# A change to a kernel

A Trainium2 kernel in raw Bass. Each change is traced through the code before it is run; then its result is given, and at the end why.

## The inputs

From the reference program:

~~~python
kernel_name = 'mk_gnn_resnorm_d2_gnn_r8_6e7853'
~~~

The reference program's inputs, by name, type and shape:

~~~text
x: float32 [6250, 128]
src: int32 [200000]
dst: int32 [200000]
edge_attr_32: float32 [200000, 32]
edge_weight: float32 [200000]
node_vec: float32 [6250]
L0_gnn_time_w: float32 [32]
L0_gnn_time_b: float32 [32]
L0_gnn_Wx: float32 [128, 128]
L0_gnn_bx: float32 [128]
L0_gnn_Wq: float32 [128, 128]
L0_gnn_bq: float32 [128]
L0_gnn_Wk: float32 [128, 128]
L0_gnn_bk: float32 [128]
L0_gnn_Wv: float32 [128, 128]
L0_gnn_bv: float32 [128]
L0_gnn_We: float32 [128, 64]
L0_gnn_W_ac: float32 [128, 128]
L0_gnn_b_ac: float32 [128]
L1_gnn_We1: float32 [256, 128]
L1_gnn_be1: float32 [128]
L1_gnn_We2: float32 [128, 128]
L1_gnn_be2: float32 [128]
L1_gnn_Wn1: float32 [256, 128]
L1_gnn_bn1: float32 [128]
L1_gnn_Wn2: float32 [128, 128]
L1_gnn_bn2: float32 [128]
~~~

## The kernel

This version passes the check below. Parts that the changes do not touch are left out, as marked.

~~~python
from contextlib import ExitStack
from math import pi
import concourse.bass as bass
from concourse import mybir
F32 = mybir.dt.float32
BF16 = mybir.dt.bfloat16
I32 = mybir.dt.int32
ALU = mybir.AluOpType
ACT = mybir.ActivationFunctionType
AX_X = mybir.AxisListType.X
P = 128
D = 128
FE = 32
J = 8
CH = P * J
HALF = CH // 2
W = 80
SLOTS = 7
G = 512
GB = G // P
ROW = 1 + D
A2 = 2 * FE + 1
NEVER = -1.0e30
LOW = -1.0e20
ROUND = 1.5 * 2.0**23
EPS = 1.0e-5
GAMMA = 0.1
def gnn_kernel(nc, x, src, dst, edge_attr, edge_weight, node_vec, time_w, time_b, Wx, bx, Wq, bq, Wk, bk,
               Wv, bv, We, W_ac, b_ac, We1, be1, We2, be2, Wn1, bn1, Wn2, bn2, out):
    N = x.shape[0]
    E = src.shape[0]
    NCH = -(-E // CH)
    LAST = E - CH
    DUP = NCH * CH - E
    SKIP = DUP // P
    TURNS = NCH // SLOTS
    NG = -(-(N + W) // G)
    NP = NG * G
    BLOCKS = NP // P
    FULL, REST = N // P, N % P
    ROUNDS = -(-N // W)
    SCALE = float(D) ** -0.5
    assert NCH % SLOTS == 0 and TURNS > 1 and REST and FULL // GB == NG - 1
    h_table = nc.dram_tensor("h_table", [NP, ROW], F32)
    qk_table = nc.dram_tensor("qk_table", [P, 2, NP], F32)
    hT_dram = nc.dram_tensor("hT_dram", [P, NP], F32)
    p_table = nc.dram_tensor("p_table", [NP, D], F32)
    r_table = nc.dram_tensor("r_table", [NP, D], F32)
    den_dram = nc.dram_tensor("den_dram", [2, NP], F32)
    start_dram = nc.dram_tensor("start_dram", [2, NCH], F32)
    with ExitStack() as whole:
        def sb(name, shape, dt=F32, ctx=whole):
            return ctx.enter_context(nc.sbuf_tensor(name, shape, dt))
        def sem(name, ctx=whole):
            return ctx.enter_context(nc.semaphore(name))
        def val(eng, v):
            return v if isinstance(v, int) else eng.snap(v)
        def again(eng, s, v):
            if not isinstance(v, int) or v > 0:
                eng.wait_ge(s, v)
# ... lines 61 to 67 stand in the diff
        wvT = sb("wvT", [P, D])
        we_bvT = sb("we_bvT", [A2, D])
        aT = sb("aT", [P, D])
        bac_c = sb("bac_c", [P, 1])
        tw_b = sb("tw_b", [P, FE])
        tb_b = sb("tb_b", [P, FE])
        acc = sb("acc", [P, 2, NP])
        eps_c = sb("eps_c", [P, 1])
        passed = sem("passed")
        early = whole.enter_context(ExitStack())
        early_sems = []
        def early_sem(name):
            early_sems.append(sem(name, early))
            return early_sems[-1]
        def col(v):
            return v.rearrange("(p o) -> p o", o=1)
        def row(v):
            return v.rearrange("(o d) -> o d", o=1)
        def place(e, g, unit):
            return g * unit if isinstance(g, int) else e.snap(g * unit, min_val=0, max_val=(NG - 1) * unit)
        PEEL = 5
        assert (NG - PEEL) % 2 == 0 and NG > PEEL + 2
        def pipelined(e, *stages):
            most = max(lag for lag, _ in stages)
            assert most + 2 <= PEEL
            def apart(t):
                for lag, stage in stages:
                    if 0 <= t - lag < NG:
                        stage(t - lag, (t - lag) % 2)
            for t in range(PEEL):
                apart(t)
            with e.Fori(0, (NG - PEEL) // 2 - 1) as m:
                for t in (PEEL, PEEL + 1):
                    for lag, stage in stages:
                        stage(m * 2 + (t - lag), (t - lag) % 2)
            for t in range(NG - 2, NG + most):
                apart(t)
        hT = sb("hT", [P, NP])
        layer0 = whole.enter_context(ExitStack())
        tops_so_far = sb("tops_so_far", [P, NP], ctx=layer0)
        wqT = sb("wqT", [P, D], ctx=layer0)
        wk = sb("wk", [P, D], ctx=layer0)
        we_bk = sb("we_bk", [P, A2], ctx=layer0)
        bq_c = sb("bq_c", [P, 1], ctx=layer0)
        with ExitStack() as ctx:
            xg = [sb(f"xg{k}", [P, GB, D], ctx=ctx) for k in range(2)]
# ... lines 114 to 121 left out
            tw_raw = sb("tw_raw", [P, FE], ctx=ctx)
            tb_raw = sb("tb_raw", [P, FE], ctx=ctx)
# ... lines 124 to 136 left out
            ps = [ctx.enter_context(nc.psum_tensor(f"psA{k}", [P, 512], F32)) for k in range(8)]
# ... lines 138 to 158 left out
            steps = ctx.enter_context(ExitStack())
            block = steps.enter_context(nc.Block())
# ... lines 161 to 190 left out
            def _(e):
# ... lines 192 to 196 left out
                e.affine_select(out=ident[:, :], in_=ident[:, :], compare_op=ALU.not_equal, fill=1.0, base=0,
                                pattern=[[-1, P]], channel_multiplier=1).then_inc(consts, 1)
                e.iota(iota_row[:, :], pattern=[[1, W]], base=0, channel_multiplier=0,
# ... lines 200 to 203 left out
            def _(e):
# ... lines 205 to 234 left out
                e.transpose(p_w2[0:2 * FE, 0:P], we_bk[:, 0:2 * FE], ident[:, :]).then_inc(w_turned, 1)
            @block.scalar
            def _(e):
# ... lines 238 to 241 left out
                e.dma_start(we_bk[:, 0:2 * FE], We).then_inc(loads, 16)
                with nc.allow_non_contiguous_dma(reason="bias columns, 128 numbers each"):
                    e.dma_start(we_bk[:, 2 * FE:A2], col(bk)).then_inc(loads, 16)
# ... lines 245 to 247 left out
                e.dma_start(tb_raw[:, :], time_b.partition_broadcast(P)).then_inc(loads, 16)
                e.dma_start(we_bvT[2 * FE:A2, :], row(bv)).then_inc(loads, 16)
                e.wait_ge(w_turned, 1)
                e.activation(wxT[:, :], p_w[:, 0:P], ACT.Copy).then_inc(w_copied, 1)
                e.activation(nv_cols[:, :], p_w[:, P:P + BLOCKS], ACT.Copy).then_inc(w_copied, 1)
                e.wait_ge(first_in, FIRST)
                def copy_x(g, k):
                    again(e, rows_full, val(e, g - 1))
                    e.wait_ge(xT_full, val(e, g + 1))
                    e.sem_inc(passed, 1)
                    e.activation(xT[k][:, :], p_xT[k][:, :], ACT.Copy).then_inc(xT_done, 1)
                def copy_h(g, k):
                    at = place(e, g, G)
                    e.wait_ge(hT_full, val(e, g + 1))
                    e.sem_inc(passed, 1)
                    e.activation(hT[:, bass.ds(at, G)], p_hT[k][:, :], ACT.Identity, bias=bx_c[:, 0:1]).then_inc(hT_done, 1)
                def store(g, k):
                    at, seen = val(e, g * G), val(e, g + 1)
                    e.wait_ge(rows_done, seen)
                    e.sem_inc(passed, 1)
                    e.dma_start(h_table[bass.ds(at, G), :].rearrange("(b p) d -> p b d", p=P), h_rows[k][:, :, :]).then_inc(h_out[k], 16)
                pipelined(e, (0, copy_x), (1, copy_h), (2, store))
                e.wait_ge(h_out[0], 16 * (NG - NG // 2))
                e.wait_ge(h_out[1], 16 * (NG // 2))
            @block.vector
            def _(e):
                e.memset(eps_c[:, :], EPS)
                e.wait_ge(dst_in, 32)
                for k, op in enumerate((ALU.min, ALU.max)):
                    e.tensor_reduce(ends_a[:, k, :], dst_a[:, :, :], AX_X, op).then_inc(ends_done, 1)
                    e.tensor_reduce(ends_z[:, k:k + 1], dst_z[:, :], AX_X, op).then_inc(ends_done, 1)
                def copy_rows(g, k):
                    blk = place(e, g, GB)
                    again(e, h_out[k], val(e, (g - k) * 8))
                    e.tensor_copy(h_rows[k][:, :, 0:1], nv_cols[:, bass.ds(blk, GB)].rearrange("p (b o) -> p b o", o=1))
                    e.wait_ge(rows_full, val(e, g + 1))
                    e.tensor_tensor(h_rows[k][:, :, 1:ROW], p_rows[k][:, :].rearrange("p (b d) -> p b d", d=D),
                                    bx_b[:, :].unsqueeze(1).broadcast_to([P, GB, D]), ALU.add).then_inc(rows_done, 1)
                e.wait_ge(w_copied, 2)
                pipelined(e, (1, copy_rows))
                e.wait_ge(w_turned, 2)
                e.tensor_copy(wqT[:, :], p_w[:, 0:P])
                e.tensor_copy(wvT[:, :], p_w[:, P:2 * P])
                e.tensor_copy(we_bvT[0:2 * FE, :], p_w2[0:2 * FE, 0:P])
                e.tensor_tensor(dT[:, :], p_w[:, 2 * P:3 * P], wac[:, :], ALU.subtract).then_inc(w_copied, 1)
                e.wait_ge(w_copied, 3)
                e.scalar_tensor_tensor(out=aT[:, :], in0=ident[:, :], scalar=-GAMMA, in1=dT[:, :], op0=ALU.mult, op1=ALU.add)
# ... lines 295 to 301 stand in the diff
                e.wait_ge(ends_done, 5)
                e.tensor_reduce(span_m[:, :], span_r[:, :], AX_X, ALU.max).then_inc(ends_done, 1)
                e.wait_ge(ends_done, 6)
                e.tensor_copy(span_i[:, :], span_m[:, :]).then_inc(ends_done, 1)
            steps.close()
        moved = sem("moved")
        back_in = sem("back_in")
        def move_windows():
            with ExitStack() as ctx:
                block = ctx.enter_context(nc.Block())
                @block.vector
                def _(e):
                    e.tensor_scalar(start_b[:, :], start_b[:, :], float(W), float(N), ALU.add, ALU.min).then_inc(moved, 1)
                    e.wait_ge(moved, 1)
                    e.tensor_copy(start_i[:, :], start_b[0:1, :]).then_inc(moved, 1)
                    e.wait_ge(moved, 2)
                    e.sem_clear(moved)
        def pick(e, index):
            return e.value_load(start_i[0:1, bass.ds(index, 1)], min_val=0, max_val=N)
        def shift(c, k):
            return c[0] + (c[1] + k) // SLOTS, (c[1] + k) % SLOTS
        def number(c):
            return c[0] * SLOTS + c[1]
        def is_last(c):
            return isinstance(c[0], int) and number(c) == NCH - 1
        def is_first(c):
            return isinstance(c[0], int) and number(c) == 0
        def gathered(c, r):
            skipped = 16 * SKIP if c[1] == SLOTS - 1 else 0
            return c[0] * (16 * J) + r * (TURNS * 16 * J - skipped) + (16 * J - (skipped if is_last(c) else 0))
        def chunks(e, run, apart_first=None):
            for u in range(SLOTS):
                (apart_first or run)((0, u))
            with e.Fori(1, TURNS - 1) as i:
                for u in range(SLOTS):
                    run((i, u))
            for u in range(SLOTS):
                run((TURNS - 1, u))
        with ExitStack() as ctx:
            he = [sb(f"he{k}", [P, J, ROW], ctx=ctx) for k in range(SLOTS)]
            rest = [sb(f"rest{k}", [P, J // 2, A2, 2], ctx=ctx) for k in range(SLOTS)]
            src_i = [sb(f"src_i{k}", [P, J], I32, ctx=ctx) for k in range(SLOTS)]
            dst_c = [sb(f"dst_c{k}", [P, J], I32, ctx=ctx) for k in range(SLOTS)]
            when = [sb(f"when{k}", [P, J], ctx=ctx) for k in range(SLOTS)]
            feat = [sb(f"feat{k}", [P, J, FE], ctx=ctx) for k in range(SLOTS)]
            qk_win = [sb(f"qk_win{k}", [P, W], ctx=ctx) for k in range(SLOTS)]
            qk_two = [sb(f"qk_two{k}", [P, 2, W], ctx=ctx) for k in range(SLOTS)]
            top_d = [sb(f"top_d{k}", [W + 1, 2, W], ctx=ctx) for k in range(SLOTS)]
# ... lines 350 to 356 stand in the diff
            heT1 = sb("heT1", [P, CH], ctx=ctx)
            heT2 = sb("heT2", [P, HALF], ctx=ctx)
            score = sb("score", [P, J, W], ctx=ctx)
            top_j = sb("top_j", [P, W], ctx=ctx)
            top_n = sb("top_n", [W, 1], ctx=ctx)
            top = sb("top", [P, W], ctx=ctx)
            rise = sb("rise", [P, W], ctx=ctx)
            fade = sb("fade", [P, W], ctx=ctx)
            prob = sb("prob", [P, J, W], ctx=ctx)
            qT = [sb(f"qT{k}", [P, G], ctx=ctx) for k in range(2)]
            qk = [sb(f"qk{k}", [P, 2, G], ctx=ctx) for k in range(2)]
            p_turn = [ctx.enter_context(nc.psum_tensor(f"p_turn{k}", [P, 512], F32)) for k in range(4)]
# ... lines 369 to 375 stand in the diff
            win_in = [early_sem(f"win_in{k}") for k in range(SLOTS)]
            rows_in = [sem(f"rows_in{k}") for k in range(SLOTS)]
            q_full = early_sem("q_full")
            q_done = early_sem("q_done")
            k1_full = early_sem("k1_full")
            k1_done = early_sem("k1_done")
            k2_full = early_sem("k2_full")
            k2_done = early_sem("k2_done")
            qk_out = [early_sem(f"qk_out{k}") for k in range(2)]
            gap_done = sem("gap_done")
            dist_done = sem("dist_done")
            turns_w_done = sem("turns_w_done")
            turns_done = sem("turns_done")
            turns_r_done = sem("turns_r_done")
            phase_done = sem("phase_done")
            he_done = sem("he_done")
            in_win_done = sem("in_win0_done")
            other_done = sem("other_done")
            turn_full = [sem(f"turn_full{q}") for q in range(3)]
            turn_done = [sem(f"turn_done{q}") for q in range(3)]
            score_full = [sem(f"score_full{h}") for h in range(2)]
            masked = [sem(f"masked{h}") for h in range(2)]
            top_j_done = sem("top_j_done")
            topT_full = sem("topT_full")
            top_n_done = sem("top_n_done")
            top_d_done = sem("top_d_done")
            top_full = sem("top_full")
            top_done = sem("top_done")
            rise_done = sem("rise_done")
            level_done = sem("level_done")
            below_done = sem("below_done")
            fade_done = sem("fade_done")
            prob_done = sem("prob_done")
            kept_top = sem("kept_top")
            faded = sem("faded")
            sum_full = sem("sum_full")
# ... lines 412 to 417 stand in the diff
                @block.gpsimd
                def _(e):
                    for k in range(SLOTS):
                        e.memset(rest[k][:, :, A2 - 1:A2, :], 1.0).then_inc(ready, 1)
                    for k in range(2):
                        e.memset(qk[k][:, 1, :], 0.0).then_inc(ready, 1)
                @block.vector
                def _(e):
                    e.memset(p_sum[:, :, :], 0.0).then_inc(ready, 1)
                    for k in range(SLOTS):
                        e.memset(qk_two[k][:, :, :], 0.0).then_inc(ready, 1)
                        e.memset(top_d[k][:, :, :], 0.0).then_inc(ready, 1)
            def layer0_round(r):
                at_first = isinstance(r, int)
                base = r * TURNS
                with ExitStack() as c2:
                    block = c2.enter_context(nc.Block())
                    def count(c):
                        return (c[0] + base) * SLOTS + c[1]
                    @block.sync
                    def _(e):
                        def store_qk(g, k):
                            at, seen = val(e, g * G), val(e, g + 1)
                            e.wait_ge(k1_done, seen)
                            e.wait_ge(k2_done, seen)
                            e.sem_inc(passed, 1)
                            e.dma_start(qk_table[:, :, bass.ds(at, G)], qk[k][:, :, :]).then_inc(qk_out[k], 16)
                        def load_window(c):
                            u = c[1]
                            start = pick(e, number(c))
                            e.dma_start(qk_win[u][:, :], qk_table[:, 0, bass.ds(start, W)]).then_inc(win_in[u], 16)
                            for k in range(2):
                                e.dma_start(qk_two[u][k:P:2, k, :], qk_table[0:2 * FE, 1, bass.ds(start, W)]).then_inc(win_in[u], 16)
                            e.dma_start(top_d[u][W:W + 1, :, :], qk_table[2 * FE:A2, 1, bass.ds(start, W)].unsqueeze(1).broadcast_to([1, 2, W])).then_inc(win_in[u], 16)
                        def load_edges(c):
                            i, u = c
                            at = LAST if is_last(c) else val(e, number(c) * CH)
                            by_p = "(j p) -> p j" if is_last(c) else "(p j) -> p j"
                            again(e, sum_full, val(e, count(c) - SLOTS + 1))
                            e.sem_inc(passed, 1)
                            with nc.allow_non_contiguous_dma(reason="order of the last chunk's edges"):
                                e.dma_start(src_i[u][:, :], src[bass.ds(at, CH)].rearrange(by_p, j=J)).then_inc(loaded[u], 16)
                                e.dma_start(when[u][:, :], edge_weight[bass.ds(at, CH)].rearrange(by_p, j=J)).then_inc(loaded[u], 16)
                                e.dma_start(feat[u][:, :, :], edge_attr[bass.ds(at, CH), :].rearrange("(j p) f -> p j f" if is_last(c) else "(p j) f -> p j f", j=J)).then_inc(loaded[u], 16)
                                e.dma_start(dst_c[u][:, :], dst[bass.ds(at, CH)].rearrange(by_p, j=J)).then_inc(loaded[u], 16)
                        def load(c):
# ... lines 464 to 493 left out
                    def _(e):
                        def turn(c):
# ... lines 496 to 500 left out
                            for k in range(J // 2):
                                mm = e.transpose(p_turn[2][:, k * P:(k + 1) * P], rest[u][:, k, 0:2 * FE, :].rearrange("p f q -> p (f q)"), ident[:, :])
                            mm.then_inc(turn_full[2], 1)
                            for h in range(2):
                                again(e, turn_done[h], n0)
                                for k in range(4):
                                    mm = e.transpose(p_turn[h][:, k * P:(k + 1) * P], he[u][:, 4 * h + k, 1:ROW], ident[:, :])
# ... lines 508 to 531 left out
                        def sums(c):
# ... lines 533 to 536 left out
                            for j in range(J):
                                e.matmul(p_sum[:, 0, :], he[u][:, j, 1:ROW], prob[:, j, :], start=(j == 0), stop=(j == J - 1))
                            for j in range(J):
                                mm = e.matmul(p_sum[0:A2, 1, :], rest[u][:, j // 2, :, j % 2], prob[:, j, :], start=(j == 0), stop=(j == J - 1))
# ... lines 541 to 548 left out
                            if not is_last(c):
                                scores(shift(c, 1))
                        def make_q(g, k):
                            at = place(e, g, G)
                            again(e, q_done, val(e, g - 1))
                            e.matmul(p_turn[k][:, :], wqT[:, :], hT[:, bass.ds(at, G)], start=True, stop=True).then_inc(q_full, 1)
                        def make_qk(g, k):
                            before = val(e, g)
                            e.wait_ge(q_done, val(e, g + 1))
                            again(e, k1_done, before)
                            e.matmul(p_turn[2][:, :], wk[:, :], qT[k][:, :], start=True, stop=True).then_inc(k1_full, 1)
                            again(e, k2_done, before)
                            e.matmul(p_turn[3][0:A2, :], we_bk[:, :], qT[k][:, :], start=True, stop=True).then_inc(k2_full, 1)
                        e.wait_ge(ready, READY)
                        if at_first:
                            pipelined(e, (0, make_q), (1, make_qk))
                            e.wait_ge(k1_done, NG)
                            e.wait_ge(k2_done, NG)
                        turn((0, 0))
                        scores((0, 0))
                        chunks(e, step)
                        sums((TURNS - 1, SLOTS - 1))
                    @block.scalar
                    def _(e):
                        def times(c):
                            u = c[1]
                            e.wait_ge(phase_done, val(e, count(c) + 1))
                            e.sem_inc(passed, 1)
                            e.activation(rest[u][:, :, 0:FE, :], feat[u][:, :, :].rearrange("p (k q) f -> p k f q", q=2), ACT.Copy)
                            part = rest[u][:, :, FE:2 * FE, :]
                            e.activation(part, part, ACT.Sin, scale=-2.0 * pi).then_inc(he_done, 1)
                        def copy_turns(c):
                            n = count(c)
                            n0, n1 = val(e, n), val(e, n + 1)
                            for q in (2, 0, 1):
                                again(e, score_full[1], n0)
                                e.wait_ge(turn_full[q], n1)
                                e.sem_inc(passed, 1)
                                to = heT2[:, :] if q == 2 else heT1[:, q * HALF:(q + 1) * HALF]
                                e.activation(to, p_turn[q][:, :], ACT.Copy).then_inc(turn_done[q], 1)
                        def exps(c):
                            n = count(c)
                            n0, n1 = val(e, n), val(e, n + 1)
                            start = pick(e, number(c))
                            e.wait_ge(below_done, n1)
                            e.sem_inc(passed, 1)
                            e.activation(prob[:, :, :], prob[:, :, :], ACT.Exp).then_inc(prob_done, 1)
                            again(e, faded, n0)
                            e.sem_inc(passed, 1)
                            e.activation(fade[:, :], rise[:, :], ACT.Exp).then_inc(fade_done, 1)
                            e.activation(tops_so_far[:, bass.ds(start, W)], top[:, :], ACT.Copy).then_inc(kept_top, 1)
                        def step(c):
                            if not is_last(c):
                                copy_turns(shift(c, 1))
                                if not is_last(shift(c, 1)):
                                    times(shift(c, 2))
                            exps(c)
                        def copy_q(g, k):
                            again(e, k2_full, val(e, g - 1))
                            e.wait_ge(q_full, val(e, g + 1))
                            e.sem_inc(passed, 1)
                            e.activation(qT[k][:, :], p_turn[k][:, :], ACT.Identity, bias=bq_c[:, 0:1]).then_inc(q_done, 1)
                        def copy_k2(g, k):
                            again(e, qk_out[k], val(e, (g - k) * 8))
                            e.wait_ge(k2_full, val(e, g + 1))
                            e.sem_inc(passed, 1)
                            e.activation(qk[k][0:A2, 1, :], p_turn[3][0:A2, :], ACT.Copy, scale=SCALE).then_inc(k2_done, 1)
                        e.wait_ge(ready, READY)
                        if at_first:
                            pipelined(e, (0, copy_q), (1, copy_k2))
                        times((0, 0))
                        times((0, 1))
                        copy_turns((0, 0))
                        chunks(e, step)
                    @block.vector
                    def _(e):
                        def phases(c):
                            i, u = c
                            n1 = val(e, count(c) + 1)
                            e.wait_ge(rows_in[u], val(e, gathered(c, r)))
                            e.tensor_tensor(gap[:, :], he[u][:, :, 0:1].rearrange("p j o -> p (j o)"), when[u][:, :], ALU.subtract).then_inc(gap_done, 1)
                            e.wait_ge(gap_done, n1)
                            e.scalar_tensor_tensor(out=dist[:, :], in0=gap[:, :], scalar=-1.0, in1=gap[:, :], op0=ALU.mult,
# ... lines 632 to 646 stand in the diff
                            n0, n1 = val(e, n), val(e, n + 1)
                            e.wait_ge(loaded[u], val(e, (i + base) * 64 + 64))
                            if is_last(c):
                                e.memset(dst_c[u][:, 0:DUP // P], -1).then_inc(cut_done, 1)
                                e.memset(dst_c[u][0:DUP % P, DUP // P:DUP // P + 1], -1).then_inc(cut_done, 1)
                                e.wait_ge(cut_done, val(e, r * 2 + 2))
                            again(e, other_done, n0)
                            e.tensor_scalar(in_win[:, :], dst_c[u][:, :], start_b[:, bass.ds(number(c), 1)], None, ALU.subtract).then_inc(in_win_done, 1)
                        def others(c):
                            n = count(c)
                            n0, n1 = val(e, n), val(e, n + 1)
                            e.wait_ge(in_win_done, n1)
# ... lines 659 to 665 stand in the diff
                            e.wait_ge(other_done, n1)
                            again(e, below_done, val(e, n))
                            for h in range(2):
                                e.wait_ge(score_full[h], n1)
                                e.scalar_tensor_tensor(out=score[:, 4 * h:4 * h + 4, :], in0=other[:, 4 * h:4 * h + 4, :], scalar=NEVER,
                                                       in1=p_score[h][:, :, :], op0=ALU.mult, op1=ALU.add).then_inc(masked[h], 1)
                            for h in range(2):
                                e.wait_ge(masked[h], n1)
                            e.tensor_reduce(top_j[:, :], score[:, :, :].rearrange("p j w -> p w j"), AX_X, ALU.max).then_inc(top_j_done, 1)
                        def tops_of_nodes(c):
                            e.wait_ge(topT_full, val(e, count(c) + 1))
                            e.tensor_reduce(top_n[:, :], p_topT, AX_X, ALU.max).then_inc(top_n_done, 1)
                        def diagonals(c):
                            e.wait_ge(top_n_done, val(e, count(c) + 1))
                            e.tensor_scalar(top_d[c[1]][0:W, 0, :], ident[0:W, 0:W], top_n[:, 0:1], None, ALU.mult).then_inc(top_d_done, 1)
                        starts = {}
                        def pick_start(c):
                            if c[1] == 0 and not is_first(c):
                                starts["before"] = pick(e, number(shift(c, -1)))
                            elif not is_first(c):
                                starts["before"] = starts["now"]
                            starts["now"] = pick(e, number(c))
                        def belows(c):
                            n = count(c)
                            n0, n1 = val(e, n), val(e, n + 1)
                            start = starts["now"]
                            again(e, kept_top, n0)
                            e.wait_ge(top_full, n1)
                            before = tops_so_far[:, bass.ds(start, W)]
                            e.tensor_tensor(top[:, :], before, p_top, ALU.max).then_inc(top_done, 1)
                            e.wait_ge(top_done, n1)
                            e.tensor_tensor(level, top[:, :], p_qbk, ALU.subtract).then_inc(level_done, 1)
                            e.tensor_tensor(rise[:, :], before, top[:, :], ALU.subtract).then_inc(rise_done, 1)
                            again(e, sum_full, n0)
                            e.wait_ge(level_done, n1)
                            e.tensor_tensor(prob[:, :, :], score[:, :, :], level.unsqueeze(1).broadcast_to([P, J, W]),
                                            ALU.subtract).then_inc(below_done, 1)
                        def add(c, start):
                            n = count(c)
                            n0, n1 = val(e, n), val(e, n + 1)
                            here = acc[:, :, bass.ds(start, W)]
                            again(e, added, n0)
                            e.wait_ge(fade_done, n1)
                            e.tensor_tensor(here, here, fade[:, :].unsqueeze(1).broadcast_to([P, 2, W]), ALU.mult).then_inc(faded, 1)
                            e.wait_ge(faded, n1)
                            e.wait_ge(sum_full, n1)
                            e.tensor_tensor(here, here, p_sum[:, :, :], ALU.add).then_inc(added, 1)
                        def step(c):
                            if not is_last(c):
                                places(shift(c, 1))
                            tops_of_nodes(c)
                            if not is_last(c):
                                others(shift(c, 1))
                            pick_start(c)
                            diagonals(c)
                            if not is_last(c) and not is_last(shift(c, 1)):
                                phases(shift(c, 2))
                            if not is_first(c):
                                add(shift(c, -1), starts["before"])
                            belows(c)
                            if not is_last(c):
                                masks(shift(c, 1))
                        def copy_k1(g, k):
                            again(e, qk_out[k], val(e, (g - k) * 8))
                            e.wait_ge(k1_full, val(e, g + 1))
                            e.tensor_scalar(qk[k][:, 0, :], p_turn[2][:, :], SCALE, None, ALU.mult).then_inc(k1_done, 1)
                        e.wait_ge(ready, READY)
# ... lines 733 to 738 stand in the diff
                        others((0, 0))
                        masks((0, 0))
                        chunks(e, step)
                        add((TURNS - 1, SLOTS - 1), starts["now"])
            layer0_round(0)
            spread_out = nc.values_load(span_i[0:1, 0:1], min_val=0, max_val=N)
            with nc.If(spread_out >= W):
                with nc.Fori(1, ROUNDS) as w:
                    move_windows()
                    layer0_round(w)
                with ExitStack() as c2:
                    block = c2.enter_context(nc.Block())
                    @block.sync
                    def _(e):
                        e.dma_start(start_b[:, :], start_dram[0, :].partition_broadcast(P)).then_inc(back_in, 16)
                    @block.vector
                    def _(e):
                        e.wait_ge(back_in, 16)
                        e.tensor_copy(start_i[:, :], start_b[0:1, :])
        with ExitStack() as c2:
            block = c2.enter_context(nc.Block())
            @block.sync
            def _(e):
                for used in early_sems:
                    e.sem_clear(used)
        early.close()
        layer0.close()
        x1_rows = sb("x1_rows", [P, BLOCKS, D])
        x1T = hT
        bn2_b = sb("bn2_b", [P, D])
        bn1_c = sb("bn1_c", [P, 1])
        wn1 = sb("wn1", [P, 2, D])
        wn2 = sb("wn2", [P, D])
        we2n = sb("we2n", [P, D])
        be2n = sb("be2n", [1, D])
        with ExitStack() as ctx:
            X = sb("X", [P, BLOCKS, D], ctx=ctx)
            we1 = sb("we1", [P, 2, D], ctx=ctx)
            we2 = sb("we2", [P, D], ctx=ctx)
            we2T = sb("we2T", [P, D], ctx=ctx)
            be2_c = sb("be2_c", [P, 1], ctx=ctx)
            be1_b = sb("be1_b", [P, D], ctx=ctx)
            nought = sb("nought", [P, G], ctx=ctx)
            den = sb("den", [BLOCKS, P], ctx=ctx)
            den_e = sb("den_e", [BLOCKS, P], ctx=ctx)
            rden = sb("rden", [BLOCKS, P], ctx=ctx)
# ... lines 785 to 799 left out
            ps = [ctx.enter_context(nc.psum_tensor(f"psC{k}", [P, 512], F32)) for k in range(8)]
# ... lines 801 to 814 left out
            block = ctx.enter_context(nc.Block())
            LOADS2 = 16 * 8
            @block.sync
            def _(e):
                e.dma_start(den_dram[0:1, :], acc[2 * FE:A2, 1, :]).then_inc(den_io, 16)
# ... lines 820 to 947 left out
            def _(e):
                def pres(g, k):
# ... lines 950 to 952 left out
                    e.tensor_tensor(mean_v[:, :], p_val[:, :], rden_b[k][:, :], ALU.mult).then_inc(s["mean_done"], 1)
# ... lines 954 to 956 left out
                    e.tensor_tensor(pre[:, :], p_anti[:, :], mean_v[:, :], ALU.add).then_inc(s["pre_done"], 1)
                def add_update(g, k):
# ... lines 959 to 962 left out
                    e.tensor_tensor(h2[:, :], hT[:, bass.ds(at, G)], upd[:, :], ALU.add).then_inc(s["h2_done"], 1)
                def moments(g, k):
# ... lines 965 to 971 left out
                    e.tensor_tensor(y[k][:, :, :], X[:, bass.ds(blk, GB), :], p_out[:, :].rearrange("p (b d) -> p b d", d=D), ALU.add).then_inc(s["y_done"], 1)
# ... lines 973 to 982 left out
                def normal(g, k):
# ... lines 984 to 990 left out
                    for b in range(GB):
                        op = e.tensor_scalar(xn[k][:, b, :], y[k][:, b, :], mv[k][:, b, 0:1], rstd[:, b:b + 1], ALU.subtract, ALU.mult)
                    op.then_inc(s["xn_done"], 1)
                def copy_r(g, k):
                    e.wait_ge(s["r_full"], val(e, g + 1))
                    again(e, r_out_d[k], val(e, (g - k) * 8))
                    e.tensor_tensor(r_rows[k][:, :, :], p_r[:, :].rearrange("p (b d) -> p b d", d=D),
                                    be1_b[:, :].unsqueeze(1).broadcast_to([P, GB, D]), ALU.add).then_inc(s["r_done"], 1)
                e.wait_ge(den_io, 32)
                e.tensor_scalar(den_e[:, :], den[:, :], 1.0e-16, None, ALU.add).then_inc(s["den_done"], 1)
# ... lines 1001 to 1008 left out
        with ExitStack() as ctx:
# ... lines 1010 to 1016 left out
            p_hot = [ctx.enter_context(nc.psum_tensor(f"p_hot{k}", [P, 512], F32)) for k in range(2)]
            p_edge = [ctx.enter_context(nc.psum_tensor(f"p_edge{k}", [P, 4, D], F32)) for k in range(2)]
            p_sum = ctx.enter_context(nc.psum_tensor("p_sum1", [P, 2, W], F32))
            p_iota = ctx.enter_context(nc.psum_tensor("p_iota", [P, W], F32))
# ... lines 1021 to 1034 left out
            def layer1_round(r):
                at_first = isinstance(r, int)
                base = r * TURNS
                with ExitStack() as c2:
                    block = c2.enter_context(nc.Block())
# ... lines 1040 to 1071 left out
                    def _(e):
# ... lines 1073 to 1092 left out
                        def sums(c):
# ... lines 1094 to 1099 left out
                            for j in range(J):
                                e.matmul(p_sum[:, 0, :], msg[u][:, j, :], hot[u][:, j, :], start=(j == 0), stop=(j == J - 1))
                            for j in range(J):
                                mm = e.matmul(p_sum[0:1, 1, :], ones[:, 0:1], hot[u][:, j, :], start=(j == 0), stop=(j == J - 1))
# ... lines 1104 to 1137 left out
                    def _(e):
                        def hots(c):
# ... lines 1140 to 1148 left out
                            e.tensor_scalar(in_win[:, :], dst_c[u][:, :], start_b[:, bass.ds(number(c), 1)], None, ALU.subtract).then_inc(in_win_done, 1)
                            e.wait_ge(in_win_done, n1)
                            e.tensor_tensor(hot[u][:, :, :], in_win[:, :].unsqueeze(2).broadcast_to([P, J, W]),
                                            p_iota[:, :].unsqueeze(1).broadcast_to([P, J, W]), ALU.is_equal).then_inc(hot_done, 1)
                        def boths(c):
# ... lines 1154 to 1156 left out
                            for h in range(2):
                                e.wait_ge(edge_full[h], n1)
                                part = msg[u][:, 4 * h:4 * h + 4, :]
                                e.tensor_tensor(part, part, p_edge[h][:, :, :], ALU.add).then_inc(both_done[h], 1)
                        def add(c):
# ... lines 1162 to 1167 left out
                            here = acc[:, 0, bass.ds(start, W)]
                            e.tensor_tensor(here, here, p_sum[:, 0, :], ALU.add).then_inc(added, 1)
                            here = acc[0:1, 1, bass.ds(start, W)]
                            e.tensor_tensor(here, here, p_sum[0:1, 1, :], ALU.add).then_inc(added2, 1)
                        def step(c):
# ... lines 1173 to 1175 left out
                            if not is_first(c):
                                add(shift(c, -1))
                        if at_first:
                            e.tensor_copy(p_iota[:, :], iota_row[:, :]).then_inc(iota_done, 1)
                            e.wait_ge(iota_done, 1)
                        hots((0, 0))
                        if at_first:
                            e.memset(acc[0:1, 1, :], 0.0).then_inc(added2, 1)
                            e.scalar_tensor_tensor(out=x1_rows[:, :, :], in0=x1_rows[:, :, :], scalar=2.0,
                                                   in1=bn2_b[:, :].unsqueeze(1).broadcast_to([P, BLOCKS, D]), op0=ALU.mult, op1=ALU.add)
                        chunks(e, step)
                        add((TURNS - 1, SLOTS - 1))
# ... lines 1188 to 1193 left out
        with ExitStack() as ctx:
# ... lines 1195 to 1202 left out
            ps = [ctx.enter_context(nc.psum_tensor(f"psE{k}", [P, 512], F32)) for k in range(4)]
# ... lines 1204 to 1207 left out
            block = ctx.enter_context(nc.Block())
# ... lines 1209 to 1257 left out
            def _(e):
                def moments(g, k):
# ... lines 1260 to 1263 left out
                    e.tensor_tensor(y[k][:, :, :], x1_rows[:, bass.ds(blk, GB), :], p_mesh[k][:, :].rearrange("p (b d) -> p b d", d=D), ALU.add).then_inc(s["y_done"], 1)
# ... lines 1265 to 1275 left out
                def scales(g, k):
# ... lines 1277 to 1281 left out
                    e.scalar_tensor_tensor(out=shift_n[:, :], in0=mv[:, :, 0:1].rearrange("p b o -> p (b o)"), scalar=-1.0,
                                           in1=rstd[:, :], op0=ALU.mult, op1=ALU.mult).then_inc(s["shift_done"], 1)
# ... lines 1284 to 1306 left out
~~~

## The check

Each version is built for the chip and then run in the instruction-level simulator with its race detector on. The run must end, and the outputs must be finite and agree with the reference within bounds. A version can fail by a data race, a semaphore race, a deadlock, NaN or inf, wrong values, a read of memory that it has not written, or a refusal by the build. The simulator fills memory that was never written with NaN and refuses most reads of bytes that still belong to an earlier tile.

## Change 1, to the kernel above

~~~diff
--- before.py
+++ after.py
@@ -61,7 +61,6 @@
         ident = sb("ident", [P, P])
         ones = sb("ones", [P, P])
         iota_row = sb("iota_row", [P, W])
-        iota_b = sb("iota_b", [P, W], BF16)
         start_i = sb("start_i", [1, NCH], I32)
         start_b = sb("start_b", [P, NCH])
         span_i = sb("span_i", [1, 1], I32)
@@ -295,7 +294,6 @@
                 e.wait_ge(loads, LOADS)
                 e.tensor_scalar(tw_b[:, :], tw_raw[:, :], 1.0 / (2.0 * pi), None, ALU.mult)
                 e.tensor_scalar(tb_b[:, :], tb_raw[:, :], 1.0 / (2.0 * pi), 0.25, ALU.mult, ALU.add)
-                e.tensor_copy(iota_b[:, :], iota_row[:, :])
                 e.wait_ge(ends_in, 32)
                 e.tensor_copy(start_i[:, :], ends_r[:, 0, :])
                 e.tensor_tensor(span_r[:, :], ends_r[:, 1, :], ends_r[:, 0, :], ALU.subtract).then_inc(ends_done, 1)
@@ -350,7 +348,6 @@
             gap = sb("gap", [P, J], ctx=ctx)
             dist = sb("dist", [P, J], ctx=ctx)
             turns_w = sb("turns_w", [P, J // 2, FE, 2], ctx=ctx)
-            turns = sb("turns", [P, J // 2, FE, 2], ctx=ctx)
             turns_r = sb("turns_r", [P, J // 2, FE, 2], ctx=ctx)
             in_win = sb("in_win", [P, J], BF16, ctx=ctx)
             other = sb("other", [P, J, W], BF16, ctx=ctx)
@@ -369,7 +366,9 @@
             p_score = [ctx.enter_context(nc.psum_tensor(f"p_score{k}", [P, J // 2, W], F32)) for k in range(2)]
             p_sum = ctx.enter_context(nc.psum_tensor("p_sum", [P, 2, W], F32))
             p_small = ctx.enter_context(nc.psum_tensor("p_small", [P, P + 2 * W], F32))
-            level = p_turn[3][:, 0:W]
+            level, p_iota0 = (p_turn[3][:, k * W:(k + 1) * W] for k in range(2))
+            p_tw, p_tb = (p_turn[3][:, 2 * W + k * FE:2 * W + (k + 1) * FE] for k in range(2))
+            turns = p_turn[3][:, 512 - J * FE:512].rearrange("p (k f q) -> p k f q", f=FE, q=2)
             p_topT, p_tops = p_small[0:W, 0:P], p_small[:, P:P + 2 * W]
             p_top, p_qbk = p_small[:, P:P + W], p_small[:, P + W:P + 2 * W]
             loaded = [sem(f"loaded{k}") for k in range(SLOTS)]
@@ -412,6 +411,7 @@
             added = sem("added")
             cut_done = sem("cut_done")
             ready = sem("ready")
+            fixed = sem("fixed")
             READY = 3 * SLOTS + 3
             with ExitStack() as c2:
                 block = c2.enter_context(nc.Block())
@@ -632,15 +632,15 @@
                                                    op1=ALU.max).then_inc(dist_done, 1)
                             e.wait_ge(dist_done, n1)
                             e.tensor_tensor(turns_w[:, :, :, :], dist[:, :].rearrange("p (k q) -> p k q", q=2).unsqueeze(2).broadcast_to([P, J // 2, FE, 2]),
-                                            tw_b[:, :].unsqueeze(1).unsqueeze(3).broadcast_to([P, J // 2, FE, 2]), ALU.mult).then_inc(turns_w_done, 1)
+                                            p_tw.unsqueeze(1).unsqueeze(3).broadcast_to([P, J // 2, FE, 2]), ALU.mult).then_inc(turns_w_done, 1)
                             e.wait_ge(turns_w_done, n1)
-                            e.tensor_tensor(turns[:, :, :, :], turns_w[:, :, :, :], tb_b[:, :].unsqueeze(1).unsqueeze(3).broadcast_to([P, J // 2, FE, 2]),
+                            e.tensor_tensor(turns, turns_w[:, :, :, :], p_tb.unsqueeze(1).unsqueeze(3).broadcast_to([P, J // 2, FE, 2]),
                                             ALU.add).then_inc(turns_done, 1)
                             e.wait_ge(turns_done, n1)
-                            e.tensor_scalar(turns_r[:, :, :, :], turns[:, :, :, :], ROUND, None, ALU.add).then_inc(turns_r_done, 1)
+                            e.tensor_scalar(turns_r[:, :, :, :], turns, ROUND, None, ALU.add).then_inc(turns_r_done, 1)
                             e.wait_ge(turns_r_done, n1)
                             e.scalar_tensor_tensor(out=rest[u][:, :, FE:2 * FE, :], in0=turns_r[:, :, :, :], scalar=-ROUND,
-                                                   in1=turns[:, :, :, :], op0=ALU.add, op1=ALU.subtract).then_inc(phase_done, 1)
+                                                   in1=turns, op0=ALU.add, op1=ALU.subtract).then_inc(phase_done, 1)
                         def places(c):
                             i, u = c
                             n = count(c)
@@ -659,7 +659,7 @@
                             for h in range(2):
                                 again(e, masked[h], n0)
                             e.tensor_tensor(other[:, :, :], in_win[:, :].unsqueeze(2).broadcast_to([P, J, W]),
-                                            iota_b[:, :].unsqueeze(1).broadcast_to([P, J, W]), ALU.not_equal).then_inc(other_done, 1)
+                                            p_iota0.unsqueeze(1).broadcast_to([P, J, W]), ALU.not_equal).then_inc(other_done, 1)
                         def masks(c):
                             n = count(c)
                             n1 = val(e, n + 1)
@@ -733,6 +733,10 @@
                         if at_first:
                             pipelined(e, (1, copy_k1))
                             e.wait_ge(k2_done, NG)
+                            e.tensor_copy(p_iota0, iota_row[:, :]).then_inc(fixed, 1)
+                            e.tensor_copy(p_tw, tw_b[:, :]).then_inc(fixed, 1)
+                            e.tensor_copy(p_tb, tb_b[:, :]).then_inc(fixed, 1)
+                            e.wait_ge(fixed, 3)
                         phases((0, 0))
                         phases((0, 1))
                         places((0, 0))
~~~

### Trace

1. The diff, hunk by hunk:
   - Hunk 1 drops the SBUF tensor `iota_b` [P, 80] BF16.
   - Hunk 2 drops the `tensor_copy` that filled it. That copy had no increment.
   - Hunk 3 drops the SBUF tensor `turns` [P, 4, 32, 2] F32.
   - Hunk 4 carves `level`, `p_iota0`, `p_tw`, `p_tb` and `turns` out of the PSUM tensor `p_turn[3]`.
   - Hunk 5 adds the semaphore `fixed`.
   - Hunk 6 makes `phases` read `p_tw` and `p_tb` and keep `turns` in PSUM.
   - Hunk 7 makes `others` read `p_iota0`.
   - Hunk 8 adds, in the first round, three copies that increment `fixed`, and a wait for 3.

2. Columns of `p_turn[3]`, 512 fp32, one 2 KiB bank:
   - `level` is 0:80 and `p_iota0` is 80:160.
   - `p_tw` is 160+0 to 192 and `p_tb` is 192:224.
   - `turns` starts at 512 - 8*32 = 256 and ends at 512.
   - 4*32*2 = 256, so `"p (k f q) -> p k f q"` gives k = 4, the old shape.
   
   Each generator yields exactly two items for two names. No slices overlap, and 224:256 is unused.

3. Bank count: `p_turn` takes 4. The two `p_score` tensors take 4*80*4 = 1280 bytes each, so one bank each. `p_sum` (640 bytes) and `p_small` (288*4 = 1152 bytes) take one each. The total is 8 before and after, since no PSUM tensor is added. SBUF use shrinks.

4. Are the new operands legal? The Trainium skill's PSUM page allows VectorE at most one tensor input from PSUM, the second being read as zeros, and demands 4-byte writes.
   - `turns_w`: in0 is `dist` (SBUF), in1 is `p_tw` (PSUM). One.
   - `turns`: in0 is `turns_w` (SBUF), in1 is `p_tb` (PSUM). One; the PSUM output is fp32.
   - `turns_r`: the single input `turns` is PSUM and the output is SBUF.
   - The last step: in0 is `turns_r` (SBUF), in1 is `turns` (PSUM). One.
   - `other`: in0 is `in_win` (SBUF), in1 is `p_iota0` (PSUM). One.
   
   The copies write fp32 into PSUM from fp32 SBUF tensors. All of these run on Vector, none on gpsimd. The broadcasts keep three free dims, [4, 32, 2] or [8, 80], as before.

5. Does the change of dtype in `others` alter the mask? `in_win` is BF16, and the iota operand is now fp32 integers 0 to 79. Integers of magnitude up to 256 are exact in bf16, so an edge inside the window compares exactly. A difference of 80 or more cannot round down to 79, and a negative one cannot round to a value of 0 or more. VectorE computes in fp32, so the mixed compare gives the same 0 or 1, stored in BF16 `other`.

6. Who else touches bank 3? `make_qk` writes `p_turn[3][0:A2, :]` on TensorE, all 512 columns, and `copy_k2` reads it on ScalarE. Both would wipe or collide with the constants if they ran later.
   - They run only inside `pipelined` under `if at_first`.
   - `copy_k2` increments `k2_done` once per g, after waiting for `k2_full` at g+1. The value NG therefore means that all NG matmuls and all NG reads of the bank have ended.
   - Vector holds `e.wait_ge(k2_done, NG)` directly before the first new copy.
   
   No access from another engine is in flight when the copies begin, and the printed wait orders them.

7. Later in the round: `copy_turns` covers q in (2, 0, 1), and the printed transposes go to `p_turn[2]` and `p_turn[h]` for h in 0, 1. These are banks 0 to 2. `p_topT`, `p_top` and `p_qbk` are in `p_small`. Lines 508 to 531 are left out; nothing printed has a semaphore for a TensorE write to `p_turn[3]` within the rounds. The bank is then used by Vector alone: `level` in `belows`, `turns` in `phases`, and the constants. For Vector's accesses the bank collision rule concerns two different engines, so the added traffic meets none.

8. Read after write on the constants: the DRAIN does not make this safe on VectorE without a semaphore. The three copies increment `fixed` by 1 each, and `e.wait_ge(fixed, 3)` precedes `phases((0, 0))`, the first reader of `p_tw`. 3 is the full sum, so one missing copy would hold the wait. `others((0, 0))` comes later still. Only Vector increments and waits, and only once, since `at_first` is false for the register w.

9. Sources of the copies: `tw_b` and `tb_b` are written by Vector in the setup block, which `steps.close()` ends before layer 0. `iota_row` is written by gpsimd in that same block. Removing the `iota_b` copy takes no wait with it: `wait_ge(loads, LOADS)` and `wait_ge(ends_in, 32)` both remain. The printed code has no remaining use of `iota_b`; layer 1 makes its own `p_iota` from `iota_row`.

10. `turns` by hand. Chunk (0, 0), n1 = 1: `turns_w` is written and `turns_w_done` reaches 1; `turns` is written and `turns_done` reaches 1; both `turns_r` and the final op follow that wait. For chunk (0, 1), the write of `turns` comes after `wait_ge(turns_w_done, 2)`, whose producer was issued behind chunk 0's final read of `turns`. VectorE is strict FIFO, so that read is ahead of the overwrite. A middle trip, `phases(shift(c, 2))`, and the last, for chunk NCH-1, have the same chain with larger counts.

11. Could `level` disturb anything? `belows` writes columns 0:80 only, in fp32, and `prob` reads `level` plus `score` from SBUF: one PSUM input. `phases` and `belows` are on one queue with disjoint columns.

12. Rounds w >= 1: do the constants survive? `move_windows` touches only `start_b` and `start_i`. `p_turn` belongs to `ctx`, which spans all rounds, and VectorE data stays until overwritten. `val(e, n)` waits on `fixed` do not exist, so no loop value is involved.

13. Semaphores: `fixed` adds one. The layer 0 list comes to roughly 70 with its early ones. Whether a left-out line reuses an uncleared number cannot be seen.

14. Weighing: no fault was found. The riskiest new access is Vector's write of constants into bank 3 after TensorE and ScalarE used it; `e.wait_ge(k2_done, NG)` closes it, and `e.wait_ge(fixed, 3)` closes the reads. The left-out TensorE lines carry the remaining doubt. The forecast is that the version should pass.

Verdict before the run: it passes the check (chance of passing: 91 in 100).

### Result

The version passed the check. It also gave the right result on a Trainium2 chip.

## Why change 1 passed

A near version failed with a data race:

~~~text
PsumBankConflict: PSUM bank conflict (core 0): DVE READ(p_turn3) and the earlier Activation WRITE(p_turn3) both use PSUM bank 3, partitions 0-31, and nothing orders them: the earlier instruction is Activation instruction #94 and engine DVE is only synchronized with Activation instructions through #92.
Prior Instruction I-3191 : ACT Activation out=[dt.float32@p_turn3_set+80:[[512, 128], [1, 80]]] in=[dt.float32@rise_set:[[80, 128], [1, 80]], 0, 1, 0] func=ActivationFunctionType.Exp  update:S[fade_done]++1
[cut]
~~~

From that version to this one:

~~~diff
--- before.py
+++ after.py
@@ -359,4 +359,5 @@
             top = sb("top", [P, W], ctx=ctx)
             rise = sb("rise", [P, W], ctx=ctx)
+            fade = sb("fade", [P, W], ctx=ctx)
             prob = sb("prob", [P, J, W], ctx=ctx)
             qT = [sb(f"qT{k}", [P, G], ctx=ctx) for k in range(2)]
@@ -364,10 +365,9 @@
             p_turn = [ctx.enter_context(nc.psum_tensor(f"p_turn{k}", [P, 512], F32)) for k in range(4)]
             p_score = [ctx.enter_context(nc.psum_tensor(f"p_score{k}", [P, J // 2, W], F32)) for k in range(2)]
-            p_bank = ctx.enter_context(nc.psum_tensor("p_bank", [P, 2 * W + J * FE], F32))
-            p_sum = p_bank[:, 0:2 * W].rearrange("p (k w) -> p k w", k=2)
+            p_sum = ctx.enter_context(nc.psum_tensor("p_sum", [P, 2, W], F32))
             p_small = ctx.enter_context(nc.psum_tensor("p_small", [P, P + 2 * W], F32))
-            level, fade, p_iota0 = (p_turn[3][:, k * W:(k + 1) * W] for k in range(3))
-            p_tw, p_tb = (p_turn[3][:, 3 * W + k * FE:3 * W + (k + 1) * FE] for k in range(2))
-            turns = p_bank[:, 2 * W:2 * W + J * FE].rearrange("p (k f q) -> p k f q", f=FE, q=2)
+            level, p_iota0 = (p_turn[3][:, k * W:(k + 1) * W] for k in range(2))
+            p_tw, p_tb = (p_turn[3][:, 2 * W + k * FE:2 * W + (k + 1) * FE] for k in range(2))
+            turns = p_turn[3][:, 512 - J * FE:512].rearrange("p (k f q) -> p k f q", f=FE, q=2)
             p_topT, p_tops = p_small[0:W, 0:P], p_small[:, P:P + 2 * W]
             p_top, p_qbk = p_small[:, P:P + W], p_small[:, P + W:P + 2 * W]
@@ -596,5 +596,5 @@
                             again(e, faded, n0)
                             e.sem_inc(passed, 1)
-                            e.activation(fade, rise[:, :], ACT.Exp).then_inc(fade_done, 1)
+                            e.activation(fade[:, :], rise[:, :], ACT.Exp).then_inc(fade_done, 1)
                             e.activation(tops_so_far[:, bass.ds(start, W)], top[:, :], ACT.Copy).then_inc(kept_top, 1)
                         def step(c):
@@ -707,5 +707,5 @@
                             again(e, added, n0)
                             e.wait_ge(fade_done, n1)
-                            e.tensor_tensor(here, here, fade.unsqueeze(1).broadcast_to([P, 2, W]), ALU.mult).then_inc(faded, 1)
+                            e.tensor_tensor(here, here, fade[:, :].unsqueeze(1).broadcast_to([P, 2, W]), ALU.mult).then_inc(faded, 1)
                             e.wait_ge(faded, n1)
                             e.wait_ge(sum_full, n1)
~~~

The easiest place to break is bank 3. `level`, `p_iota0`, `p_tw`, `p_tb` and `turns` now share `p_turn[3]`, and Vector reads it in `others` and `phases` at points that wait for neither TensorE nor ScalarE to leave that bank.

The PSUM skill page gives the deciding rule: two engines must be kept apart per bank × 32-partition quadrant, even at disjoint columns. During set-up, `make_qk` writes the bank and `copy_k2` reads it; `e.wait_ge(k2_done, NG)` stands before the three new copies. `e.wait_ge(fixed, 3)` then orders the copies before their readers. After that the printed rounds leave the bank to Vector, because `fade = sb("fade", [P, W], ctx=ctx)` keeps ScalarE's result in SBUF.

The near version placed `fade` at columns 80:160 of the same bank. Its message names the Activation write at `p_turn3_set+80`, updating `fade_done`, and an unordered DVE read of bank 3. Only `add` waits for `fade_done`, while `others(shift(c, 1))` and `phases(shift(c, 2))` read the bank earlier in `step`. The DVE instruction is cut from the message; it is likely the `p_iota0` read in `others`, the first of these. Moving `fade` to SBUF removes ScalarE from the bank during the rounds.

The near version also placed `turns` beside `p_sum` in `p_bank`, where TensorE writes; no run shows a conflict there.

The trace in hindsight. The forecast was right. Step 6 decided the set-up order and step 7 the later sole use by Vector; step 8 closed the reads of the constants. Step 4 is false in "The broadcasts keep three free dims, [4, 32, 2] or [8, 80]": [8, 80] is two free dims, only [4, 32, 2] is three. Nothing depended on it.

Recounted: the slices end at 80, 160, 192 and 224, `turns` fills 256:512, the PSUM tensors take 8 banks, and the printed semaphores visible in layer 0 come to about 70.

Step 7 rested partly on the left-out TensorE lines and step 13 on semaphores not printed. The simulator pass settles both for the checker, and the chip run gave the right result.

To carry over. When constants or scratch move into a PSUM bank, list every engine that touches that bank in set-up and in the loop, and find a wait ordering each pair of different engines on the same bank and quadrant, even where their columns are disjoint.
